# Group-normalised directional convolution with depthwise taps, GELU and wrapped differences

A Trainium2 kernel in raw Bass, and a series of changes to it. Each change is traced through the code, then its result is given.

Each of the 16 images is cut into seven tiles of eight rows, and a body of 14 steps handles two images; `loop` runs eight bodies, the last one outside the engine loop. Vector computes the group statistics, adds the depthwise taps that tensor leaves out, and multiplies and accumulates the direction maps. Tensor runs part of the depthwise taps and the pointwise products as high and low splits into PSUM. Scalar normalises, applies GELU and adds the bias, pool forms the low splits of the tiles, the wrapped differences and the final sum, and sync loads images and stores tiles. Two image buffers `xpad`, two buffers per tile stage and three PSUM groups for the maps are reused, and counting semaphores with computed wait values order every hand-over.

## The reference

~~~python
import numpy as np
import jax
import jax.numpy as jnp
def _softmax(x, axis=-1):
    return jax.nn.softmax(x, axis=axis)
def _gelu(x):
    return jax.nn.gelu(x, approximate=True)
def _silu(x):
    return jax.nn.silu(x)
def _sigmoid(x):
    return jax.nn.sigmoid(x)
def _layernorm(x, axis=-1, eps=1e-5):
    m = jnp.mean(x, axis=axis, keepdims=True)
    v = jnp.var(x, axis=axis, keepdims=True)
    return (x - m) / jnp.sqrt(v + eps)
def _scatter_add(tgt, idx, src, axis=0):
    return tgt.at[idx].add(src)
def _segment_sum(src, seg, n):
    return jax.ops.segment_sum(src, seg, n)
kernel_name = 'mk_conv_preact_d1_conv_nchw256_efd0a5'
def setup_inputs(seed: int = 0):
    np.random.seed(seed)
    _w = jnp.asarray
    def _rec_inputs():
        import jax
        import jax.numpy as jnp
        _gk = jax.random.key(seed)
        x = -0.0003957 + 1 * jax.random.normal(jax.random.fold_in(_gk, 1), (16, 256, 56, 56), jnp.float32)
        return x
    x = _rec_inputs()
    def _L0_conv_setup():
        import jax, jax.numpy as jnp
        import numpy as np
        OFFSETS8 = ((0, 1), (0, -1), (1, 0), (-1, 0), (1, 1), (1, -1), (-1, 1), (-1, -1))
        DIRS = 8
        key = jax.random.key(seed)
        k1, k2, k3, k4 = jax.random.split(key, 4)
        B, C, H, W = (16, 256, 56, 56)
        x = jax.random.normal(k1, (B, C, H, W), dtype=jnp.float32)
        dw_weight = jax.random.normal(k2, (C, 1, 3, 3), dtype=jnp.float32) * 0.1
        pw_weight = jax.random.normal(k3, (DIRS * C, C), dtype=jnp.float32) * 0.05
        pw_bias = jax.random.normal(k4, (DIRS * C,), dtype=jnp.float32) * 0.01
        return {'x': x, 'dw_weight': dw_weight, 'pw_weight': pw_weight, 'pw_bias': pw_bias}
    _L0_conv_all = _L0_conv_setup()
    _L0_conv_in = {k: v for k, v in _L0_conv_all.items() if k in ('dw_weight', 'pw_weight', 'pw_bias', )}
    del _L0_conv_all
    return {
        "x": x,
        "L0_conv_dw_weight": _L0_conv_in["dw_weight"],
        "L0_conv_pw_weight": _L0_conv_in["pw_weight"],
        "L0_conv_pw_bias": _L0_conv_in["pw_bias"],
    }
def reference(x, L0_conv_dw_weight, L0_conv_pw_weight, L0_conv_pw_bias):
    import jax
    import jax.numpy as jnp
    def _L0_conv_ref(x, dw_weight, pw_weight, pw_bias):
        import jax, jax.numpy as jnp
        import numpy as np
        OFFSETS8 = ((0, 1), (0, -1), (1, 0), (-1, 0), (1, 1), (1, -1), (-1, 1), (-1, -1))
        DIRS = 8
        B, C, H, W = x.shape
        h = jax.lax.conv_general_dilated(x, dw_weight, window_strides=(1, 1), padding=((1, 1), (1, 1)), dimension_numbers=('NCHW', 'OIHW', 'NCHW'), feature_group_count=C)
        h = jax.nn.gelu(h, approximate=False)
        maps = jnp.einsum('bchw,oc->bohw', h, pw_weight) + pw_bias[None, :, None, None]
        maps = maps.reshape(B, DIRS, C, H, W)
        out = jnp.zeros_like(x)
        for i, (dx, dy) in enumerate(OFFSETS8):
            diff = jnp.roll(x, shift=(dy, dx), axis=(-2, -1)) - x
            out = out + maps[:, i] * diff
        return out
    def _gn(v, G=32, eps=1e-5):
        B_, C_, H_, W_ = v.shape
        g = v.reshape(B_, G, C_ // G, H_, W_)
        m = jnp.mean(g, axis=(2, 3, 4), keepdims=True)
        s = jnp.var(g, axis=(2, 3, 4), keepdims=True)
        return ((g - m) / jnp.sqrt(s + eps)).reshape(v.shape)
    def _ln_c(v, eps=1e-6):
        m = jnp.mean(v, axis=1, keepdims=True)
        s = jnp.var(v, axis=1, keepdims=True)
        return (v - m) / jnp.sqrt(s + eps)
    def _ln_t(v, eps=1e-5):
        m = jnp.mean(v, axis=-1, keepdims=True)
        s = jnp.var(v, axis=-1, keepdims=True)
        return (v - m) / jnp.sqrt(s + eps)
    def _to_tokens(v):
        B_, C_, H_, W_ = v.shape
        return v.reshape(B_, C_, H_ * W_).transpose(0, 2, 1)
    def _from_tokens(t, like):
        B_, C_, H_, W_ = like.shape
        return t.transpose(0, 2, 1).reshape(B_, C_, H_, W_)
    x = x + _L0_conv_ref(_gn(x), L0_conv_dw_weight, L0_conv_pw_weight, L0_conv_pw_bias)
    return x
_drawn_inputs = setup_inputs
def setup_inputs(seed=0):
    import zlib
    import numpy as np
    out = dict(_drawn_inputs(seed))
    spreads = {}
    factors = {}
    for name, (base, spread) in spreads.items():
        noise = np.random.default_rng([zlib.crc32(name.encode()), seed]).standard_normal(out[name].shape)
        drawn = base * np.exp(spread * noise) if base else spread * noise
        out[name] = jnp.asarray(drawn.astype(out[name].dtype))
    for name, factor in factors.items():
        out[name] = (out[name] * factor).astype(out[name].dtype)
    return out
~~~

## The kernel

This version passes the check below.

~~~python
import concourse.bass as bass
from concourse import mybir
from contextlib import ExitStack
def preact_directional_conv(nc, x, pw_t, pw_b, dw, out):
    F32, F32R = mybir.dt.float32, mybir.dt.float32r
    ALU, ACT, AX = mybir.AluOpType, mybir.ActivationFunctionType, mybir.AxisListType
    P = 128
    B, C, H, W = x.shape
    HALVES = C // P
    DIRS = 8
    ROWS = 8
    TILES = H // ROWS
    PX = ROWS * W
    HP, WP = H + 2, W + 2
    TR = ROWS + 2
    PLANE = HP * WP
    GROUP = 8
    EPS = 1e-5
    STEPS = 2 * TILES
    BODIES = B // 2
    BANK = 512
    E3 = (ROWS + 1) * WP
    E1 = ROWS * WP
    PAIRS = ((0, 1, 1, WP), (2, 3, 3, 1), (4, 7, 0, WP + 1), (6, 5, 2, WP - 1))
    NP = len(PAIRS)
    TAPS_PE = ((0, 1, 2, 3), (0, 1, 2, 3))
    TAPS_DVE = tuple(tuple(t for t in range(9) if t not in pe) for pe in TAPS_PE)
    ND = max(len(t) for t in TAPS_PE)
    def taps_before(n, g):
        return n * (len(TAPS_DVE[0]) + len(TAPS_DVE[1])) + sum(len(t) for t in TAPS_DVE[:g])
    PAIRS_BODY = STEPS * HALVES * NP
    GROUPS = [q % 3 for q in range(PAIRS_BODY - 1)] + [1]
    def last_user(q):
        p = q - 1
        while GROUPS[p % PAIRS_BODY] != GROUPS[q]:
            p -= 1
        return p
    x_src = x.rearrange("b (g p) h w -> b g p h w", p=P)
    out_dst = out.rearrange("b (g p) h w -> b p g (h w)", p=P)
    ctx = ExitStack()
    with ctx:
        def sb(name, shape, dt=F32):
            return ctx.enter_context(nc.sbuf_tensor(name, shape, dt))
        def sem(name):
            return ctx.enter_context(nc.semaphore(name))
        def window(base, dims):
            return bass.AP(base.tensor, base.offset, [list(base.ap[0])] + [list(d) for d in dims])
        GUARD = 2
        xpad_t = [sb(f"xpad{i}", [P, GUARD + HALVES * PLANE]) for i in range(2)]
        xpad = [t[:, GUARD:].rearrange("p (g r c) -> p g r c", g=HALVES, c=WP) for t in xpad_t]
        xn = [sb(f"xn{i}", [P, HALVES, TR, WP]) for i in range(2)]
        xhi = [sb(f"xhi{i}", [P, HALVES, TR, WP], F32R) for i in range(2)]
        xlo = [sb(f"xlo{i}", [P, HALVES, TR, WP], F32R) for i in range(2)]
        hid = [sb(f"hid{i}", [P, HALVES, PX]) for i in range(2)]
        hhi = [sb(f"hhi{i}", [P, HALVES, PX], F32R) for i in range(2)]
        hlo = [sb(f"hlo{i}", [P, HALVES, PX], F32R) for i in range(2)]
        ediff = [sb(f"ediff{i}", [P, 3 * E3 + E1]) for i in range(2)]
        acc = [sb(f"acc{i}", [P, 2, PX]) for i in range(2)]
        outb = [sb(f"outb{i}", [P, HALVES, PX]) for i in range(2)]
        w_raw = xpad_t[1][:, 0:HALVES * DIRS * C].rearrange("p (k m) -> p k m", k=HALVES)
        w_hi = sb("w_hi", [P, HALVES, DIRS * C], F32R)
        w_lo = sb("w_lo", [P, HALVES, DIRS * C], F32R)
        dw_f = sb("dw_f", [P, HALVES, 9])
        dw_hi = sb("dw_hi", [P, HALVES, 9], F32R)
        dw_lo = sb("dw_lo", [P, HALVES, 9])
        diag_hi = sb("diag_hi", [P, HALVES, ND, P], F32R)
        diag_lo = sb("diag_lo", [P, HALVES, ND, P], F32R)
        ident = sb("ident", [P, P])
        pb_f = sb("pb_f", [P, HALVES, DIRS])
        zeros = sb("zeros", [P, HALVES, 1, WP])
        neg_half = sb("neg_half", [P, HALVES])
        bn = sb("bn", [P, HALVES, TILES, 6])
        moments = sb("moments", [P, 32])
        mom_t = sb("mom_t", [P, 32])
        sums = sb("sums", [P, 4])
        mean_t = sb("mean_t", [P, 32])
        dev_t = sb("dev_t", [P, 32])
        devs_t = sb("devs_t", [P, 32])
        mean_b = sb("mean_b", [P, 32])
        devs_b = sb("devs_b", [P, 32])
        var_eps = sb("var_eps", [P, HALVES])
        neg_mean = sb("neg_mean", [P, HALVES])
        rstd = [sb(f"rstd{i}", [P, HALVES]) for i in range(2)]
        shift = [sb(f"shift{i}", [P, HALVES]) for i in range(2)]
        bias = [sb(f"bias{i}", [P, HALVES, DIRS]) for i in range(2)]
        psum = ctx.enter_context(nc.psum_tensor("psum", [P, 8, BANK], F32))
        def conv_bank(g):
            return psum[:, g, 0:PX]
        def maps(q):
            b = 2 + 2 * GROUPS[q % PAIRS_BODY]
            return psum[:, b:b + 2, 0:PX]
        weights_in = sem("weights_in")
        small_in = sem("small_in")
        x_in = [sem(f"x_in{i}") for i in range(2)]
        out_sent = [sem(f"out_sent{i}") for i in range(2)]
        consts = sem("consts")
        split = sem("split")
        taps_split = sem("taps_split")
        stat = sem("stat")
        scales = sem("scales")
        wraps = sem("wraps")
        xn_s = sem("xn_s")
        xhi_s = sem("xhi_s")
        xlo_s = sem("xlo_s")
        conv_s = sem("conv_s")
        tap_s = sem("tap_s")
        gelu_s = sem("gelu_s")
        hhi_s = sem("hhi_s")
        hlo_s = sem("hlo_s")
        ediff_s = sem("ediff_s")
        maps_s = sem("maps_s")
        biased_s = sem("biased_s")
        prod_s = sem("prod_s")
        acc_s = sem("acc_s")
        fold_s = sem("fold_s")
        final_s = sem("final_s")
        PROD0, ACC0, FINAL0, SENT0 = NP, NP - 1, HALVES, 16
        STAT = HALVES * TILES + 14
        CONSTS = 7
        block = ctx.enter_context(nc.Block())
        def loop(engine, body):
            with engine.Fori(0, BODIES - 1) as i:
                body(i * STEPS, i * 2, False)
            body((BODIES - 1) * STEPS, (BODIES - 1) * 2, True)
        @block.sync
        def _(sp):
            def load_image(b, par):
                for g in range(HALVES):
                    sp.dma_start(xpad[par][:, g, 1:H + 1, 1:W + 1], x_src[b, g]).then_inc(x_in[par], 16)
            load_image(0, 0)
            for par in range(2):
                sp.sem_inc(out_sent[par], SENT0)
            sp.dma_start(dw_f[:], dw.rearrange("(g p) t -> p g t", p=P)).then_inc(small_in, 16)
            sp.dma_start(pb_f[:], pw_b).then_inc(small_in, 16)
            sp.dma_start(w_raw, pw_t.rearrange("(k p) m -> p k m", p=P)).then_inc(weights_in, 16)
            sp.wait_ge(split, 2)
            def body(n0, b0, last):
                for nl in range(STEPS):
                    t, par = nl % TILES, (nl // TILES) % 2
                    if t == 0 and not (last and nl):
                        sp.wait_ge(final_s, n0 * 2 + nl * 2 + FINAL0)
                        load_image(b0 + par + 1, 1 - par)
                    sp.wait_ge(final_s, n0 * 2 + (nl * 2 + 2 + FINAL0))
                    sp.dma_start(out_dst[b0 + par, :, :, t * PX:(t + 1) * PX],
                                 outb[nl % 2][:]).then_inc(out_sent[nl % 2], 16)
            loop(sp, body)
            for par in range(2):
                sp.wait_ge(out_sent[par], 16 * B * TILES // 2 + SENT0)
        @block.gpsimd
        def _(pool):
            nc.gpsimd.memset(ident[:], 0.0).then_inc(consts, 1)
            pool.wait_ge(consts, 1)
            nc.gpsimd.affine_select(out=ident[:], in_=ident[:], compare_op=ALU.not_equal, fill=1.0, base=0,
                                    pattern=[[-1, P]], channel_multiplier=1).then_inc(consts, 1)
            nc.gpsimd.memset(neg_half[:], -0.5).then_inc(consts, 1)
            nc.gpsimd.memset(zeros[:], 0.0).then_inc(consts, 1)
            nc.gpsimd.memset(xpad_t[0][:, 0:GUARD], 0.0).then_inc(consts, 1)
            for par in range(2):
                nc.gpsimd.memset(xn[par][:], 0.0).then_inc(consts, 1)
            pool.sem_inc(final_s, FINAL0)
            def norm_scales(j, par):
                pool.wait_ge(stat, j * STAT + STAT)
                nc.gpsimd.tensor_tensor(rstd[par][:], var_eps[:], neg_half[:], ALU.pow).then_inc(scales, 1)
                pool.wait_ge(scales, j * 3 + 1)
                nc.gpsimd.tensor_tensor(shift[par][:], neg_mean[:], rstd[par][:], ALU.mult).then_inc(scales, 1)
                nc.gpsimd.tensor_tensor(bias[par][:], pb_f[:], window(rstd[par][:], [[1, HALVES], [0, DIRS]]),
                                        ALU.mult).then_inc(scales, 1)
            def split_x(n, nl):
                par = nl % 2
                pool.wait_ge(xhi_s, n + 1)
                nc.gpsimd.tensor_tensor(xlo[par][:], xn[par][:], xhi[par][:].bitcast(F32),
                                        ALU.subtract).then_inc(xlo_s, 1)
            def split_h(n, nl):
                par = nl % 2
                pool.wait_ge(hhi_s, n + 1)
                nc.gpsimd.tensor_tensor(hlo[par][:], hid[par][:], hhi[par][:].bitcast(F32),
                                        ALU.subtract).then_inc(hlo_s, 1)
            def differences(n, nl, b, g):
                t, par = nl % TILES, (nl // TILES) % 2
                top = GUARD + g * PLANE + t * ROWS * WP
                above = xpad_t[par][:, top - 1:top]
                center = xpad_t[par][:, top + WP:top + WP + 1]
                left = xpad_t[par][:, top + WP - 1:top + WP]
                if t == 0 and g == 0:
                    pool.wait_ge(wraps, b * 4 + 4)
                pool.wait_ge(prod_s, n * 2 * NP + (g * NP - NP + PROD0))
                nc.gpsimd.tensor_tensor(
                    window(ediff[g][:, 0:1], [[E3, 3], [1, E3]]), window(above, [[1, 3], [1, E3]]),
                    window(center, [[0, 3], [1, E3]]), ALU.subtract).then_inc(ediff_s, 1)
                nc.gpsimd.tensor_tensor(
                    ediff[g][:, 3 * E3:], window(left, [[1, E1]]), window(center, [[1, E1]]),
                    ALU.subtract).then_inc(ediff_s, 1)
            def finish(n, nl, g):
                t, par = nl % TILES, (nl // TILES) % 2
                if g == 0:
                    pool.wait_ge(out_sent[nl % 2], (n - nl) * 8 + (16 * (nl // 2) + SENT0))
                pool.wait_ge(acc_s, n * 2 * (NP - 1) + (g + 1) * (NP - 1) + ACC0)
                o = outb[nl % 2][:, g, :]
                nc.gpsimd.tensor_tensor(o, acc[g][:, 0, :], acc[g][:, 1, :], ALU.subtract).then_inc(fold_s, 1)
                pool.wait_ge(fold_s, n * 2 + g + 1)
                o = o.rearrange("p (r c) -> p r c", c=W)
                nc.gpsimd.tensor_tensor(o, o, xpad[par][:, g, t * ROWS + 1:(t + 1) * ROWS + 1, 1:W + 1],
                                        ALU.add).then_inc(final_s, 1)
            pool.wait_ge(consts, CONSTS)
            pool.wait_ge(small_in, 32)
            norm_scales(0, 0)
            split_x(0, 0)
            split_x(1, 1)
            differences(0, 0, 0, 0)
            pool.wait_ge(split, 2)
            nc.gpsimd.memset(xpad_t[1][:, 0:GUARD], 0.0).then_inc(consts, 1)
            pool.wait_ge(consts, CONSTS + 1)
            split_h(0, 0)
            split_x(2, 2)
            def body(n0, b0, last):
                for nl in range(STEPS):
                    t, par, n = nl % TILES, nl // TILES, n0 + nl
                    for g in range(HALVES):
                        if g == 0:
                            differences(n, nl, b0 + par, 1)
                            if not (last and nl + 1 >= STEPS):
                                split_h(n + 1, nl + 1)
                        else:
                            if not (last and nl + 1 >= STEPS):
                                differences(n + 1, nl + 1, b0 + (nl + 1) // TILES, 0)
                            if not (last and nl + 3 >= STEPS):
                                split_x(n + 3, nl + 3)
                            if t == 3 and not (last and par):
                                norm_scales(b0 + par + 1, 1 - par)
                        finish(n, nl, g)
            loop(pool, body)
        @block.scalar
        def _(act):
            def wrap(b, par):
                act.wait_ge(x_in[par], (b - par) * 16 + 32)
                v = xpad[par]
                nc.scalar.copy(v[:, :, 1:H + 1, 0:1], v[:, :, 1:H + 1, W:W + 1]).then_inc(wraps, 1)
                nc.scalar.copy(v[:, :, 1:H + 1, W + 1:WP], v[:, :, 1:H + 1, 1:2]).then_inc(wraps, 1)
                act.wait_ge(wraps, b * 4 + 2)
                nc.scalar.copy(v[:, :, 0:1, :], v[:, :, H:H + 1, :]).then_inc(wraps, 1)
                nc.scalar.copy(v[:, :, H + 1:HP, :], v[:, :, 1:2, :]).then_inc(wraps, 1)
            def normalise(nl, b):
                t, par, ip = nl % TILES, nl % 2, (nl // TILES) % 2
                r0, r1 = (1 if t == 0 else 0), (TR - 1 if t == TILES - 1 else TR)
                if t == 0:
                    nc.scalar.copy(xn[par][:, :, 0:1, :], zeros[:]).then_inc(xn_s, 1)
                    act.wait_ge(scales, b * 3 + 3)
                if t == TILES - 1:
                    nc.scalar.copy(xn[par][:, :, TR - 1:TR, :], zeros[:]).then_inc(xn_s, 1)
                for g in range(HALVES):
                    nc.scalar.activation(
                        xn[par][:, g, r0:r1, 1:W + 1], xpad[ip][:, g, t * ROWS + r0:t * ROWS + r1, 1:W + 1],
                        ACT.Identity, bias=shift[ip][:, g:g + 1], scale=rstd[ip][:, g:g + 1]).then_inc(xn_s, 1)
            def split_x_hi(nl, b):
                t, par = nl % TILES, nl % 2
                act.wait_ge(xn_s, b * (2 * TILES + 2) + (2 * (t + 1) + 1 + (t == TILES - 1)))
                nc.scalar.copy(xhi[par][:], xn[par][:]).then_inc(xhi_s, 1)
            def gelu(n, nl, g):
                act.wait_ge(tap_s, taps_before(n, g + 1))
                nc.scalar.activation(hid[nl % 2][:, g, :], conv_bank(g), ACT.Gelu).then_inc(gelu_s, 1)
            def split_h_hi(n, nl):
                act.wait_ge(gelu_s, n * 2 + 2)
                nc.scalar.copy(hhi[nl % 2][:], hid[nl % 2][:]).then_inc(hhi_s, 1)
            def add_bias(n0, q, k):
                ip, g = (q // (2 * NP * TILES)) % 2, (q // NP) % 2
                for side in range(2):
                    d = PAIRS[k][side]
                    act.wait_ge(maps_s, n0 * (4 * NP) + (2 * q + side + 1))
                    m = maps(q)[:, side, :]
                    nc.scalar.activation(m, m, ACT.Identity, bias=bias[ip][:, g, d:d + 1],
                                         scale=rstd[ip][:, g:g + 1]).then_inc(biased_s, 1)
            wrap(0, 0)
            act.wait_ge(consts, CONSTS)
            normalise(0, 0)
            split_x_hi(0, 0)
            normalise(1, 0)
            split_x_hi(1, 0)
            gelu(0, 0, 0)
            gelu(0, 0, 1)
            split_h_hi(0, 0)
            normalise(2, 0)
            split_x_hi(2, 0)
            gelu(1, 1, 0)
            def body(n0, b0, last):
                for nl in range(STEPS):
                    t, par, n = nl % TILES, nl // TILES, n0 + nl
                    more = lambda k: not (last and nl + k >= STEPS)
                    b3 = b0 + (nl + 3) // TILES
                    q = nl * 2 * NP
                    add_bias(n0, q, 0)
                    if more(1):
                        gelu(n + 1, nl + 1, 1)
                    add_bias(n0, q + 1, 1)
                    if more(1):
                        split_h_hi(n + 1, nl + 1)
                    add_bias(n0, q + 2, 2)
                    if more(3):
                        normalise(nl + 3, b3)
                    add_bias(n0, q + 3, 3)
                    if more(3):
                        split_x_hi(nl + 3, b3)
                    add_bias(n0, q + 4, 0)
                    if more(2):
                        gelu(n + 2, nl + 2, 0)
                    add_bias(n0, q + 5, 1)
                    if t == 2 and not (last and par):
                        wrap(b0 + par + 1, 1 - par)
                    add_bias(n0, q + 6, 2)
                    add_bias(n0, q + 7, 3)
            loop(act, body)
        @block.vector
        def _(dve):
            def image_stats(b, par, first, count):
                for c in range(first, first + count):
                    g, t = divmod(c, TILES)
                    if c == 0:
                        dve.wait_ge(x_in[par], (b - par) * 16 + 32)
                    nc.vector.bn_stats(bn[:, g, t, :], xpad[par][:, g, 1 + t * ROWS:1 + (t + 1) * ROWS, 1:W + 1]
                                       ).then_inc(stat, 1)
            def group_stats(b):
                done = [HALVES * TILES]
                def then(ins):
                    ins.then_inc(stat, 1)
                    done[0] += 1
                def wait():
                    dve.wait_ge(stat, b * STAT + done[0])
                by8 = lambda v: v.rearrange("p (a e) -> p a e", e=GROUP)
                wide = lambda v: window(v, [[1, 32 // GROUP], [0, GROUP]])
                wait()
                then(nc.vector.memset(moments[:, 2 * HALVES:], 0.0))
                for g in range(HALVES):
                    then(nc.vector.bn_aggr(moments[:, 2 * g:2 * g + 2], bn[:, g, :, :].rearrange("p t s -> p (t s)")))
                wait()
                then(nc.vector.transpose(mom_t[:], moments[:]))
                wait()
                then(nc.vector.reduce_sum(sums[:], by8(mom_t[:]), axis=AX.X))
                wait()
                then(nc.vector.tensor_scalar(by8(mean_t[:]), wide(sums[:]), 1.0 / GROUP, None, ALU.mult))
                wait()
                then(nc.vector.tensor_tensor(dev_t[:], mom_t[:], mean_t[:], ALU.subtract))
                wait()
                then(nc.vector.tensor_tensor(dev_t[:], dev_t[:], dev_t[:], ALU.mult))
                wait()
                then(nc.vector.reduce_sum(sums[:], by8(dev_t[:]), axis=AX.X))
                wait()
                then(nc.vector.tensor_scalar(by8(devs_t[:]), wide(sums[:]), 1.0 / GROUP, None, ALU.mult))
                wait()
                then(nc.vector.transpose(mean_b[:], mean_t[:]))
                then(nc.vector.transpose(devs_b[:], devs_t[:]))
                wait()
                then(nc.vector.scalar_tensor_tensor(var_eps[:], mean_b[:, 1:4:2], EPS, devs_b[:, 0:3:2],
                                                    ALU.add, ALU.add))
                then(nc.vector.tensor_scalar(neg_mean[:], mean_b[:, 0:3:2], -1.0, None, ALU.mult))
            def multiply(n0, q, k):
                m, g = q // NP, (q // NP) % 2
                if k == 0:
                    dve.wait_ge(ediff_s, n0 * 4 + (2 * m + 2))
                    dve.wait_ge(final_s, n0 * 2 + (m - 1 + FINAL0))
                dve.wait_ge(biased_s, n0 * (4 * NP) + (2 * q + 2))
                _, _, e, step = PAIRS[k]
                diff = window(ediff[g][:, e * E3 + 1:e * E3 + 2], [[step, 2], [WP, ROWS], [1, W]])
                a = maps(q).rearrange("p s (r c) -> p s r c", c=W)
                to = acc[g][:].rearrange("p s (r c) -> p s r c", c=W) if k == 0 else a
                nc.vector.tensor_tensor(to, a, diff, ALU.mult).then_inc(prod_s, 1)
            def accumulate(n0, q, k):
                m, g = q // NP, (q // NP) % 2
                dve.wait_ge(prod_s, n0 * (2 * NP) + (q + 1 + PROD0))
                if k > 1:
                    dve.wait_ge(acc_s, n0 * 2 * (NP - 1) + (m * (NP - 1) + k - 1 + ACC0))
                nc.vector.tensor_tensor(acc[g][:], maps(q), acc[g][:], ALU.add).then_inc(acc_s, 1)
            def tap(n, nl, g, j):
                if j >= len(TAPS_DVE[g]):
                    return
                ky, kx = divmod(TAPS_DVE[g][j], 3)
                if j == 0:
                    dve.wait_ge(conv_s, n * 2 + (g + 1))
                else:
                    dve.wait_ge(tap_s, taps_before(n, g) + j)
                bank = conv_bank(g).rearrange("p (r c) -> p r c", c=W)
                nc.vector.scalar_tensor_tensor(
                    bank, xn[nl % 2][:, g, ky:ky + ROWS, kx:kx + W], dw_f[:, g, TAPS_DVE[g][j]:TAPS_DVE[g][j] + 1],
                    bank, ALU.mult, ALU.add).then_inc(tap_s, 1)
            image_stats(0, 0, 0, HALVES * TILES)
            group_stats(0)
            dve.wait_ge(small_in, 32)
            nc.vector.tensor_copy(dw_hi[:], dw_f[:]).then_inc(taps_split, 1)
            dve.wait_ge(taps_split, 1)
            nc.vector.tensor_tensor(dw_lo[:], dw_f[:], dw_hi[:].bitcast(F32), ALU.subtract).then_inc(taps_split, 1)
            dve.wait_ge(taps_split, 2)
            dve.wait_ge(consts, 2)
            for g in range(HALVES):
                for j, t in enumerate(TAPS_PE[g]):
                    for diag, w in ((diag_hi, dw_hi[:].bitcast(F32)), (diag_lo, dw_lo[:])):
                        nc.vector.tensor_scalar(diag[:, g, j, :], ident[:], w[:, g, t:t + 1], None,
                                                ALU.mult).then_inc(taps_split, 1)
            dve.wait_ge(weights_in, 16)
            nc.vector.tensor_copy(w_hi[:], w_raw).then_inc(split, 1)
            dve.wait_ge(split, 1)
            nc.vector.tensor_tensor(w_lo[:], w_raw, w_hi[:].bitcast(F32), ALU.subtract).then_inc(split, 1)
            dve.sem_inc(prod_s, PROD0)
            dve.sem_inc(acc_s, ACC0)
            for n in range(2):
                for g in range(HALVES):
                    for j in range(9):
                        tap(n, n, g, j)
            MEASURE = {(1, 1): 3, (2, 0): 4, (2, 1): 4, (3, 0): 3}
            def body(n0, b0, last):
                for nl in range(STEPS):
                    t, par, n = nl % TILES, nl // TILES, n0 + nl
                    first = 0
                    for g in range(HALVES):
                        q = (nl * 2 + g) * NP
                        taps = not (last and nl + 2 >= STEPS)
                        def beside(j):
                            if taps:
                                tap(n + 2, nl + 2, g, j)
                        measure = MEASURE.get((t, g), 0) if not (last and par) else 0
                        done = sum(v for k, v in MEASURE.items() if k < (t, g))
                        multiply(n0, q, 0)
                        if measure:
                            image_stats(b0 + par + 1, 1 - par, done, measure)
                        multiply(n0, q + 1, 1)
                        beside(0)
                        accumulate(n0, q + 1, 1)
                        beside(1)
                        multiply(n0, q + 2, 2)
                        beside(2)
                        accumulate(n0, q + 2, 2)
                        beside(3)
                        multiply(n0, q + 3, 3)
                        beside(4)
                        accumulate(n0, q + 3, 3)
                        for j in range(5, 9):
                            beside(j)
                        if (t, g) == (3, 0) and not (last and par):
                            group_stats(b0 + par + 1)
            loop(dve, body)
        @block.tensor
        def _(pe):
            def conv(n, nl, g):
                par, bank = nl % 2, conv_bank(g)
                pe.wait_ge(xhi_s, n + 1)
                if not (isinstance(n, int) and n == 0):
                    pe.wait_ge(gelu_s, n * 2 + (g - 1))
                def products(diag, xs, start, stop):
                    for j, t in enumerate(TAPS_PE[g]):
                        ky, kx = divmod(t, 3)
                        last = nc.tensor.matmul(bank, diag[:, g, j, :], xs[par][:, g, ky:ky + ROWS, kx:kx + W],
                                                start=start and j == 0, stop=stop and j == len(TAPS_PE[g]) - 1)
                    return last
                products(diag_hi, xhi, True, False)
                products(diag_lo, xhi, False, False)
                pe.wait_ge(xlo_s, n + 1)
                products(diag_hi, xlo, False, True).then_inc(conv_s, 1)
            def pointwise(n0, n, nl, q, k):
                par, g = nl % 2, (q // NP) % 2
                p = last_user(q)
                if p % NP == 0:
                    pe.wait_ge(prod_s, n0 * (2 * NP) + (p + 1 + PROD0))
                else:
                    pe.wait_ge(acc_s, n0 * 2 * (NP - 1) + ((p // NP) * (NP - 1) + p % NP + ACC0))
                if g == 0 and k == 0:
                    pe.wait_ge(hhi_s, n + 1)
                for side in range(2):
                    col = PAIRS[k][side] * C + g * P
                    steps = [(w, hhi, kk) for kk in range(HALVES) for w in (w_hi, w_lo)]
                    steps += [(w_hi, hlo, kk) for kk in range(HALVES)]
                    for s, (w, h, kk) in enumerate(steps):
                        if g == 0 and k == 0 and side == 0 and s == 2 * HALVES:
                            pe.wait_ge(hlo_s, n + 1)
                        last = nc.tensor.matmul(maps(q)[:, side, :], w[:, kk, col:col + P], h[par][:, kk, :],
                                                start=s == 0, stop=s == len(steps) - 1)
                    last.then_inc(maps_s, 1)
            pe.wait_ge(taps_split, 2 + 2 * sum(len(t) for t in TAPS_PE))
            for n in range(2):
                for g in range(HALVES):
                    conv(n, n, g)
            pe.wait_ge(split, 2)
            def body(n0, b0, last):
                for nl in range(STEPS):
                    n = n0 + nl
                    for g in range(HALVES):
                        q = (nl * 2 + g) * NP
                        pointwise(n0, n, nl, q, 0)
                        if not (last and nl + 2 >= STEPS):
                            conv(n + 2, nl + 2, g)
                        for k in range(1, NP):
                            pointwise(n0, n, nl, q + k, k)
            loop(pe, body)
def kernel(x, L0_conv_dw_weight, L0_conv_pw_weight, L0_conv_pw_bias):
    import numpy as np
    import concourse.bacc as bacc
    from concourse.bass_utils import run_bass_kernel_spmd
    x = np.ascontiguousarray(x)
    arrays = {
        "x": x,
        "pw_t": np.ascontiguousarray(np.asarray(L0_conv_pw_weight).T),
        "pw_b": np.ascontiguousarray(np.asarray(L0_conv_pw_bias).reshape(8, -1, 128).transpose(2, 1, 0)),
        "dw": np.ascontiguousarray(L0_conv_dw_weight).reshape(x.shape[1], 9),
    }
    nc = bacc.Bacc("TRN2", target_bir_lowering=False, num_devices=1)
    args = {k: nc.dram_tensor(k, a.shape, mybir.dt.from_np(a.dtype), kind="ExternalInput").ap()
            for k, a in arrays.items()}
    out = nc.dram_tensor("out", x.shape, mybir.dt.float32, kind="ExternalOutput").ap()
    preact_directional_conv(nc, out=out, **args)
    r = run_bass_kernel_spmd(nc, [arrays], core_ids=[0])
    return r.results[0]["out"]
~~~

## The check

Each version is built for the chip and then run in the instruction-level simulator with its race detector on. The run must end, and the outputs must be finite and agree with the reference within bounds. A version can fail by a data race (a PSUM bank conflict among them), a semaphore race, a deadlock, NaN or inf, wrong values, a read of memory that it has not written, or a refusal by the build. The simulator fills memory that was never written with NaN and refuses most reads of bytes that still belong to an earlier tile.

## Change 1, to the kernel above

~~~diff
--- before.py
+++ after.py
@@ -90,12 +90,10 @@
             b = 2 + 2 * GROUPS[q % PAIRS_BODY]
             return psum[:, b:b + 2, 0:PX]
         weights_in = sem("weights_in")
-        small_in = sem("small_in")
         x_in = [sem(f"x_in{i}") for i in range(2)]
         out_sent = [sem(f"out_sent{i}") for i in range(2)]
         consts = sem("consts")
         split = sem("split")
-        taps_split = sem("taps_split")
         stat = sem("stat")
         scales = sem("scales")
         wraps = sem("wraps")
@@ -114,7 +112,7 @@
         acc_s = sem("acc_s")
         fold_s = sem("fold_s")
         final_s = sem("final_s")
-        PROD0, ACC0, FINAL0, SENT0 = NP, NP - 1, HALVES, 16
+        PROD0, ACC0, FINAL0 = NP, NP - 1, HALVES
         STAT = HALVES * TILES + 14
         CONSTS = 7
         block = ctx.enter_context(nc.Block())
@@ -128,10 +126,8 @@
                 for g in range(HALVES):
                     sp.dma_start(xpad[par][:, g, 1:H + 1, 1:W + 1], x_src[b, g]).then_inc(x_in[par], 16)
             load_image(0, 0)
-            for par in range(2):
-                sp.sem_inc(out_sent[par], SENT0)
-            sp.dma_start(dw_f[:], dw.rearrange("(g p) t -> p g t", p=P)).then_inc(small_in, 16)
-            sp.dma_start(pb_f[:], pw_b).then_inc(small_in, 16)
+            sp.dma_start(dw_f[:], dw.rearrange("(g p) t -> p g t", p=P)).then_inc(weights_in, 16)
+            sp.dma_start(pb_f[:], pw_b).then_inc(weights_in, 16)
             sp.dma_start(w_raw, pw_t.rearrange("(k p) m -> p k m", p=P)).then_inc(weights_in, 16)
             sp.wait_ge(split, 2)
             def body(n0, b0, last):
@@ -145,7 +141,7 @@
                                  outb[nl % 2][:]).then_inc(out_sent[nl % 2], 16)
             loop(sp, body)
             for par in range(2):
-                sp.wait_ge(out_sent[par], 16 * B * TILES // 2 + SENT0)
+                sp.wait_ge(out_sent[par], 16 * B * TILES // 2)
         @block.gpsimd
         def _(pool):
             nc.gpsimd.memset(ident[:], 0.0).then_inc(consts, 1)
@@ -157,6 +153,8 @@
             nc.gpsimd.memset(xpad_t[0][:, 0:GUARD], 0.0).then_inc(consts, 1)
             for par in range(2):
                 nc.gpsimd.memset(xn[par][:], 0.0).then_inc(consts, 1)
+            pool.wait_ge(split, 2)
+            nc.gpsimd.memset(xpad_t[1][:, 0:GUARD], 0.0).then_inc(consts, 1)
             pool.sem_inc(final_s, FINAL0)
             def norm_scales(j, par):
                 pool.wait_ge(stat, j * STAT + STAT)
@@ -193,7 +191,7 @@
             def finish(n, nl, g):
                 t, par = nl % TILES, (nl // TILES) % 2
                 if g == 0:
-                    pool.wait_ge(out_sent[nl % 2], (n - nl) * 8 + (16 * (nl // 2) + SENT0))
+                    pool.wait_ge(out_sent[nl % 2], (n - nl) * 8 + 16 * (nl // 2))
                 pool.wait_ge(acc_s, n * 2 * (NP - 1) + (g + 1) * (NP - 1) + ACC0)
                 o = outb[nl % 2][:, g, :]
                 nc.gpsimd.tensor_tensor(o, acc[g][:, 0, :], acc[g][:, 1, :], ALU.subtract).then_inc(fold_s, 1)
@@ -201,15 +199,10 @@
                 o = o.rearrange("p (r c) -> p r c", c=W)
                 nc.gpsimd.tensor_tensor(o, o, xpad[par][:, g, t * ROWS + 1:(t + 1) * ROWS + 1, 1:W + 1],
                                         ALU.add).then_inc(final_s, 1)
-            pool.wait_ge(consts, CONSTS)
-            pool.wait_ge(small_in, 32)
             norm_scales(0, 0)
             split_x(0, 0)
             split_x(1, 1)
             differences(0, 0, 0, 0)
-            pool.wait_ge(split, 2)
-            nc.gpsimd.memset(xpad_t[1][:, 0:GUARD], 0.0).then_inc(consts, 1)
-            pool.wait_ge(consts, CONSTS + 1)
             split_h(0, 0)
             split_x(2, 2)
             def body(n0, b0, last):
@@ -382,21 +375,20 @@
                     bank, ALU.mult, ALU.add).then_inc(tap_s, 1)
             image_stats(0, 0, 0, HALVES * TILES)
             group_stats(0)
-            dve.wait_ge(small_in, 32)
-            nc.vector.tensor_copy(dw_hi[:], dw_f[:]).then_inc(taps_split, 1)
-            dve.wait_ge(taps_split, 1)
-            nc.vector.tensor_tensor(dw_lo[:], dw_f[:], dw_hi[:].bitcast(F32), ALU.subtract).then_inc(taps_split, 1)
-            dve.wait_ge(taps_split, 2)
+            dve.wait_ge(weights_in, 48)
+            nc.vector.tensor_copy(w_hi[:], w_raw).then_inc(split, 1)
+            dve.wait_ge(split, 1)
+            nc.vector.tensor_tensor(w_lo[:], w_raw, w_hi[:].bitcast(F32), ALU.subtract).then_inc(split, 1)
+            nc.vector.tensor_copy(dw_hi[:], dw_f[:]).then_inc(split, 1)
+            dve.wait_ge(split, 3)
+            nc.vector.tensor_tensor(dw_lo[:], dw_f[:], dw_hi[:].bitcast(F32), ALU.subtract).then_inc(split, 1)
+            dve.wait_ge(split, 4)
             dve.wait_ge(consts, 2)
             for g in range(HALVES):
                 for j, t in enumerate(TAPS_PE[g]):
                     for diag, w in ((diag_hi, dw_hi[:].bitcast(F32)), (diag_lo, dw_lo[:])):
                         nc.vector.tensor_scalar(diag[:, g, j, :], ident[:], w[:, g, t:t + 1], None,
-                                                ALU.mult).then_inc(taps_split, 1)
-            dve.wait_ge(weights_in, 16)
-            nc.vector.tensor_copy(w_hi[:], w_raw).then_inc(split, 1)
-            dve.wait_ge(split, 1)
-            nc.vector.tensor_tensor(w_lo[:], w_raw, w_hi[:].bitcast(F32), ALU.subtract).then_inc(split, 1)
+                                                ALU.mult).then_inc(split, 1)
             dve.sem_inc(prod_s, PROD0)
             dve.sem_inc(acc_s, ACC0)
             for n in range(2):
@@ -471,11 +463,10 @@
                         last = nc.tensor.matmul(maps(q)[:, side, :], w[:, kk, col:col + P], h[par][:, kk, :],
                                                 start=s == 0, stop=s == len(steps) - 1)
                     last.then_inc(maps_s, 1)
-            pe.wait_ge(taps_split, 2 + 2 * sum(len(t) for t in TAPS_PE))
+            pe.wait_ge(split, 4 + 2 * sum(len(t) for t in TAPS_PE))
             for n in range(2):
                 for g in range(HALVES):
                     conv(n, n, g)
-            pe.wait_ge(split, 2)
             def body(n0, b0, last):
                 for nl in range(STEPS):
                     n = n0 + nl
~~~

The change folds `small_in` into `weights_in` and `taps_split` into `split`, drops the `SENT0` offset, moves the `xpad_t[1]` guard memset ahead of `norm_scales`, and removes pool's waits on `consts` for `CONSTS` and `CONSTS + 1` and its wait on `small_in`. Two things are to be checked: whether the `neg_half` memset is ordered before `norm_scales(0, 0)` reads it, and whether the moved guard memset is ordered before `differences` reads `xpad_t[1]`.

The `neg_half` memset is the third increment of `consts`. Before `norm_scales(0, 0)` reads it, pool waits for `consts` at 1, which covers only the `ident` memset, for `split` at 2 and for `stat` at 28. Vector raises both of those without awaiting pool: `group_stats(0)` and the two weight splits wait on `x_in`, `stat`, `weights_in` and `split`, and `dve.wait_ge(consts, 2)` comes after `dve.wait_ge(split, 4)`. So `ALU.pow` reads `neg_half` with no wait that includes its memset, which is a data race. By the Trainium skill's GPSIMD Engine Reference, a Q7 core finishes its share of an instruction before the next; each core reads its own partitions here, so the check's rule breaks and the chip is not harmed.

The guard memset follows `split` at 2, when both reads of `w_raw` are done. `differences` first reads `xpad_t[1]` for image 1, after `pool.wait_ge(scales, j * 3 + 1)` has awaited an instruction behind the memset on strict FIFO cores. This place holds.

Verdict: it fails with a data race.

Result: the version failed with a data race.

~~~text
RaceCondition: Single-core race (core 0)
READ(neg_half) without proper synchronization with prior op WRITE(neg_half) which is Pool instruction #8, but this READ is only synchronized with Pool instructions through #5.
Prior Instruction I-247 :  PL Memset out=[dt.float32@neg_half_set:[[2, 128], [1, 2]]] mode=Const constant=3204448256  update:S[consts]++1
Current Instruction I-256 :  PL TensorTensor wait:S[stat]>=28 out=[dt.float32@rstd0_set:[[2, 128], [1, 2]]] in=[dt.float32@var_eps_set:[[2, 128], [1, 2]], dt.float32@neg_half_set:[[2, 128], [1, 2]]] op=AluOpType.pow  update:S[scales]++1
~~~

## Change 2, to the kernel above

~~~diff
--- before.py
+++ after.py
@@ -114,7 +114,7 @@
         acc_s = sem("acc_s")
         fold_s = sem("fold_s")
         final_s = sem("final_s")
-        PROD0, ACC0, FINAL0, SENT0 = NP, NP - 1, HALVES, 16
+        PROD0, ACC0, FINAL0 = NP, NP - 1, HALVES
         STAT = HALVES * TILES + 14
         CONSTS = 7
         block = ctx.enter_context(nc.Block())
@@ -128,8 +128,6 @@
                 for g in range(HALVES):
                     sp.dma_start(xpad[par][:, g, 1:H + 1, 1:W + 1], x_src[b, g]).then_inc(x_in[par], 16)
             load_image(0, 0)
-            for par in range(2):
-                sp.sem_inc(out_sent[par], SENT0)
             sp.dma_start(dw_f[:], dw.rearrange("(g p) t -> p g t", p=P)).then_inc(small_in, 16)
             sp.dma_start(pb_f[:], pw_b).then_inc(small_in, 16)
             sp.dma_start(w_raw, pw_t.rearrange("(k p) m -> p k m", p=P)).then_inc(weights_in, 16)
@@ -145,7 +143,7 @@
                                  outb[nl % 2][:]).then_inc(out_sent[nl % 2], 16)
             loop(sp, body)
             for par in range(2):
-                sp.wait_ge(out_sent[par], 16 * B * TILES // 2 + SENT0)
+                sp.wait_ge(out_sent[par], 16 * B * TILES // 2)
         @block.gpsimd
         def _(pool):
             nc.gpsimd.memset(ident[:], 0.0).then_inc(consts, 1)
@@ -193,7 +191,7 @@
             def finish(n, nl, g):
                 t, par = nl % TILES, (nl // TILES) % 2
                 if g == 0:
-                    pool.wait_ge(out_sent[nl % 2], (n - nl) * 8 + (16 * (nl // 2) + SENT0))
+                    pool.wait_ge(out_sent[nl % 2], (n - nl) * 8 + 16 * (nl // 2))
                 pool.wait_ge(acc_s, n * 2 * (NP - 1) + (g + 1) * (NP - 1) + ACC0)
                 o = outb[nl % 2][:, g, :]
                 nc.gpsimd.tensor_tensor(o, acc[g][:, 0, :], acc[g][:, 1, :], ALU.subtract).then_inc(fold_s, 1)
@@ -207,9 +205,6 @@
             split_x(0, 0)
             split_x(1, 1)
             differences(0, 0, 0, 0)
-            pool.wait_ge(split, 2)
-            nc.gpsimd.memset(xpad_t[1][:, 0:GUARD], 0.0).then_inc(consts, 1)
-            pool.wait_ge(consts, CONSTS + 1)
             split_h(0, 0)
             split_x(2, 2)
             def body(n0, b0, last):
~~~

The change drops the `SENT0` offset from `out_sent` and all its waits, and removes pool's wait on `split` together with the memset of `xpad_t[1]`'s guard. Two things are to be checked: whether every guard element of `xpad_t[1]` that `differences` reads is written and stays out of `out`, and whether each `out_sent` wait in `finish` still covers the store that last read that `outb`.

For an odd image, half 0, tile 0, `top` is 2, so `above` starts at element 1 of `xpad_t[1]`, while `left` and `center` start at 59 and 60. Element 1 is the only guard element read. The `w_raw` load writes it, since `w_raw` covers elements 0 to 4095. Pool's wait on `wraps` orders the two: `wrap(1, 1)` awaits an image load that sync issues after `split` reaches 2, and vector raises `split` after `weights_in`. The weight enters only element 0 of `ediff[0]`. `multiply` starts its windows at `e * E3 + 1`, so nothing reads that element and `out` is free of it.

Each `outb` is stored every second step, at 16 per store. Before step n its buffer has had n // 2 stores. The wait asks `(n - nl) * 8`, which is 112 or seven stores per earlier body, plus `16 * (nl // 2)`: exactly those stores, with `out_sent` starting at 0. Steps 0 and 1 ask 0 and follow no store. The final waits ask 896, which is 56 stores.

Verdict: it passes the check.

Result: the version passed the check.

## Change 3, to the kernel above

~~~diff
--- before.py
+++ after.py
@@ -19,15 +19,20 @@
     STEPS = 2 * TILES
     BODIES = B // 2
     BANK = 512
+    SLICES = 4
+    SROWS = H // SLICES
     E3 = (ROWS + 1) * WP
     E1 = ROWS * WP
     PAIRS = ((0, 1, 1, WP), (2, 3, 3, 1), (4, 7, 0, WP + 1), (6, 5, 2, WP - 1))
     NP = len(PAIRS)
-    TAPS_PE = ((0, 1, 2, 3), (0, 1, 2, 3))
+    TAPS_PE = ((0, 1, 2), (0, 1, 2))
     TAPS_DVE = tuple(tuple(t for t in range(9) if t not in pe) for pe in TAPS_PE)
     ND = max(len(t) for t in TAPS_PE)
     def taps_before(n, g):
         return n * (len(TAPS_DVE[0]) + len(TAPS_DVE[1])) + sum(len(t) for t in TAPS_DVE[:g])
+    SPARED = (0, 1)
+    ADDS = tuple(NP - 1 - sp for sp in SPARED)
+    ACCS = sum(ADDS)
     PAIRS_BODY = STEPS * HALVES * NP
     GROUPS = [q % 3 for q in range(PAIRS_BODY - 1)] + [1]
     def last_user(q):
~~~

The change moves tap 3 of each half from `TAPS_PE` to `TAPS_DVE` and defines `SLICES`, `SROWS`, `SPARED`, `ADDS` and `ACCS`, which nothing else uses. Two things are to be checked: whether the counts awaited on `taps_split` and `tap_s` match the increments made with three and six taps, and whether vector issues all six taps before any `gelu` wait on which its own progress depends.

Each half now has three entries in `TAPS_PE` and six in `TAPS_DVE`. `taps_split` receives one increment each from `dw_hi` and `dw_lo` and 2 * 3 * 2 = 12 from the diagonals. Tensor awaits 2 + 2 * 6 = 14, the same number. `ND` is 3, and j indexes 0 to 2. `taps_before(n, g)` becomes 12n + 6g, `gelu` awaits 12n + 6(g + 1), and each `tap` adds one, so these counts agree too.

In the body `beside` is called with j from 0 to 8. Calls 0 to 5 issue taps and 6 to 8 return. For half 0 all six stand before vector's `multiply` of pair q + 4 and need maps no later than q + 3. Scalar biases those four maps before `gelu(n + 2, nl + 2, 0)`. For half 1 the six precede the next step, and scalar has issued `add_bias` through q + 7 before `gelu(n + 1, nl + 1, 1)` there. In the prologue, `gelu(0, 0, 0)` needs six taps, which wait for `conv(0, 0, 0)` and for one another. The sixth tap waits on vector's own previous tap alone, so no circle forms.

Verdict: it passes the check.

Result: the version passed the check.

## Change 4, on top of change 2

~~~diff
--- before.py
+++ after.py
@@ -128,8 +128,8 @@
                 for g in range(HALVES):
                     sp.dma_start(xpad[par][:, g, 1:H + 1, 1:W + 1], x_src[b, g]).then_inc(x_in[par], 16)
             load_image(0, 0)
-            sp.dma_start(dw_f[:], dw.rearrange("(g p) t -> p g t", p=P)).then_inc(small_in, 16)
-            sp.dma_start(pb_f[:], pw_b).then_inc(small_in, 16)
+            sp.dma_start(dw_f[:], dw.rearrange("(g p) t -> p g t", p=P)).then_inc(weights_in, 16)
+            sp.dma_start(pb_f[:], pw_b).then_inc(weights_in, 16)
             sp.dma_start(w_raw, pw_t.rearrange("(k p) m -> p k m", p=P)).then_inc(weights_in, 16)
             sp.wait_ge(split, 2)
             def body(n0, b0, last):
@@ -200,11 +200,13 @@
                 nc.gpsimd.tensor_tensor(o, o, xpad[par][:, g, t * ROWS + 1:(t + 1) * ROWS + 1, 1:W + 1],
                                         ALU.add).then_inc(final_s, 1)
             pool.wait_ge(consts, CONSTS)
-            pool.wait_ge(small_in, 32)
             norm_scales(0, 0)
             split_x(0, 0)
             split_x(1, 1)
             differences(0, 0, 0, 0)
+            pool.wait_ge(split, 2)
+            nc.gpsimd.memset(xpad_t[1][:, 0:GUARD], 0.0).then_inc(consts, 1)
+            pool.wait_ge(consts, CONSTS + 1)
             split_h(0, 0)
             split_x(2, 2)
             def body(n0, b0, last):
@@ -377,21 +379,20 @@
                     bank, ALU.mult, ALU.add).then_inc(tap_s, 1)
             image_stats(0, 0, 0, HALVES * TILES)
             group_stats(0)
-            dve.wait_ge(small_in, 32)
-            nc.vector.tensor_copy(dw_hi[:], dw_f[:]).then_inc(taps_split, 1)
-            dve.wait_ge(taps_split, 1)
-            nc.vector.tensor_tensor(dw_lo[:], dw_f[:], dw_hi[:].bitcast(F32), ALU.subtract).then_inc(taps_split, 1)
-            dve.wait_ge(taps_split, 2)
+            dve.wait_ge(weights_in, 48)
+            nc.vector.tensor_copy(w_hi[:], w_raw).then_inc(split, 1)
+            dve.wait_ge(split, 1)
+            nc.vector.tensor_tensor(w_lo[:], w_raw, w_hi[:].bitcast(F32), ALU.subtract).then_inc(split, 1)
+            nc.vector.tensor_copy(dw_hi[:], dw_f[:]).then_inc(split, 1)
+            dve.wait_ge(split, 3)
+            nc.vector.tensor_tensor(dw_lo[:], dw_f[:], dw_hi[:].bitcast(F32), ALU.subtract).then_inc(split, 1)
+            dve.wait_ge(split, 4)
             dve.wait_ge(consts, 2)
             for g in range(HALVES):
                 for j, t in enumerate(TAPS_PE[g]):
                     for diag, w in ((diag_hi, dw_hi[:].bitcast(F32)), (diag_lo, dw_lo[:])):
                         nc.vector.tensor_scalar(diag[:, g, j, :], ident[:], w[:, g, t:t + 1], None,
-                                                ALU.mult).then_inc(taps_split, 1)
-            dve.wait_ge(weights_in, 16)
-            nc.vector.tensor_copy(w_hi[:], w_raw).then_inc(split, 1)
-            dve.wait_ge(split, 1)
-            nc.vector.tensor_tensor(w_lo[:], w_raw, w_hi[:].bitcast(F32), ALU.subtract).then_inc(split, 1)
+                                                ALU.mult).then_inc(split, 1)
             dve.sem_inc(prod_s, PROD0)
             dve.sem_inc(acc_s, ACC0)
             for n in range(2):
~~~

The change moves the `dw_f` and `pb_f` loads to `weights_in`, counts vector's weight and tap splits on `split`, drops pool's `small_in` wait, and restores the memset of `xpad_t[1]`'s guard. Two things are to be checked: whether the semaphore tensor awaits before its first `conv` still receives the increments it needs, and whether the `pb_f` load is ordered before `norm_scales(0, 0)` reads it.

Tensor's first wait is `pe.wait_ge(taps_split, 2 + 2 * sum(len(t) for t in TAPS_PE))`, which asks 18. The diff turns all 18 increments of `taps_split` into increments of `split`, so `taps_split` stays at 0. Tensor never starts `conv`, vector's first `tap` waits for `conv_s`, scalar's `gelu` for `tap_s`, and pool's `split_h(0, 0)` for `hhi_s`. This is a fault, but a deadlock shows only when nothing can move, and pool reaches `norm_scales(0, 0)` without tensor.

The `pb_f` load is the second of three that raise `weights_in`, from 16 to 32. Before reading `pb_f` pool waits for `consts` at 7, `stat` at 28 and `scales` at 1. `stat` reaches 28 at the end of `group_stats(0)`, and vector's `dve.wait_ge(weights_in, 48)` stands after it. That chain proves only that the `x` loads landed, not a load issued later on the queue.

The `bias` multiply thus reads `pb_f` with no wait on its load. This data race is met first, and on the chip the bias could be read before it arrives.

Verdict: it fails with a data race.

Result: the version failed with a data race.

~~~text
RaceCondition: Single-core race (core 0)
READ(pb_f) without proper synchronization with prior op WRITE(pb_f) that updates weights_in to 32, but this READ only waited on weights_in >= 0. The prior op is SDMA packets on HWDGE queue of SP (qSPDynamicHW) engines 0,1,2,3,4,5,6,7,8,9,10,11,12,13,14,15 (#3 on engine 0).
Prior Instruction I-55 :  SP DMACopy out=[dt.float32@pb_f_set:[[16, 128], [1, 16]]] in=[dt.float32@pw_b_set:[[16, 128], [1, 16]]] queue=qSPDynamicHW mode=Copy oob_is_err=True cce_op=AluOpType.bypass single_packet=False ant_dge_precooked=True  update:S[weights_in]+=16
Current Instruction I-258 :  PL TensorTensor out=[dt.float32@bias0_set:[[16, 128], [1, 16]]] in=[dt.float32@pb_f_set:[[16, 128], [1, 16]], dt.float32@rstd0_set:[[2, 128], [1, 2], [0, 8]]] op=AluOpType.mult  update:S[scales]++1
~~~

## Change 5, to the kernel above

~~~diff
--- before.py
+++ after.py
@@ -145,7 +145,7 @@
                                  outb[nl % 2][:]).then_inc(out_sent[nl % 2], 16)
             loop(sp, body)
             for par in range(2):
-                sp.wait_ge(out_sent[par], 16 * B * TILES // 2 + SENT0)
+                sp.wait_ge(out_sent[par], 16 * B * TILES // 2)
         @block.gpsimd
         def _(pool):
             nc.gpsimd.memset(ident[:], 0.0).then_inc(consts, 1)
~~~

The change removes `SENT0` from the two `out_sent` waits with which sync ends, leaving the initial `sem_inc` and the wait in `finish` as they were. Two things are to be checked: whether each final wait can be met only after the last store on that `out_sent` has landed, and whether `out` is complete when the block ends.

Sync executes `sp.sem_inc(out_sent[par], SENT0)` once per buffer, so each `out_sent` starts at 16. The 112 steps alternate between two buffers, giving 56 stores of 16 each, and each semaphore ends at 16 + 896 = 912. The changed wait asks 16 * 16 * 7 // 2 = 896. With the starting 16, that is met after 55 stores, so the 56th on each semaphore is not awaited.

The last two stores belong to steps 110 and 111 and write tiles 5 and 6 of image 15. Pool's last waits in `finish`, at `nl` 12 and 13 of the body with n0 = 98, ask 784 + 96 + 16 = 896. They stand before those two stores, and sync issues the stores only after the `final_s` increments that follow. No other engine waits on `out_sent`.

The block therefore ends with the increments to 912 on both semaphores awaited by nobody. This is a semaphore race, and the last two tiles of `out` are not known to have landed when the program ends.

Verdict: it fails with a semaphore race.

Result: the version failed with a semaphore race.

~~~text
SemaphoreRace: The program ends on core 0 but no engine of the core is ordered after these semaphore increments. Wait for each on core 0 before the program ends (a plain Pool drain also waits for Pool's own DMAs):
  semaphore $104 out_sent0: SP (I-237) (incremented it to 912)
  semaphore $105 out_sent1: SP (I-239) (incremented it to 912)
~~~
